# A change to a kernel

A Trainium2 kernel in raw Bass. Each change is traced through the code before it is run; then its result is given, and at the end why.

## The inputs

From the reference program:

~~~python
kernel_name = 'mk_macaron_d1_jaxref_r8_c2b3c5'
~~~

The reference program's inputs, by name, type and shape:

~~~text
L0_attn_x: float32 [16, 256, 128]
L0_attn_Wq: float32 [128, 128]
L0_attn_bq: float32 [128]
L0_attn_Wk: float32 [128, 128]
L0_attn_bk: float32 [128]
L0_attn_Wv: float32 [128, 128]
L0_attn_bv: float32 [128]
L0_attn_Wo: float32 [128, 128]
L0_attn_bo: float32 [128]
L0_ffn_w1_w: float32 [512, 128]
L0_ffn_w1_s: float32 [512]
L0_ffn_w2_w: float32 [512, 128]
L0_ffn_w2_s: float32 [512]
L0_ffn_h1_w: float32 [512, 512]
L0_ffn_h1_s: float32 [512]
L0_ffn_h2_w: float32 [512, 512]
L0_ffn_h2_s: float32 [512]
L0_ffn_w3_w: float32 [128, 512]
L0_ffn_w3_s: float32 [128]
~~~

## The kernel

This version passes the check below. Parts that the changes do not touch are left out, as marked.

~~~python
from contextlib import ExitStack
import concourse.bass as bass
from concourse import mybir
F32 = mybir.dt.float32
F32R = mybir.dt.float32r
I32 = mybir.dt.int32
ALU = mybir.AluOpType
ACT = mybir.ActivationFunctionType
AX = mybir.AxisListType
P = 128
BANKS = 8
TOK = 512
TT = TOK // P
HT = 4
SLOTS = 4
EPS = 1e-5
RSQRT_MAGIC = 0x5F3759DF
NEWTON = 3
HEADS, HD = 16, 8
PAIRS = HEADS // 2
SEQ = 256
SCALE = HD ** -0.5
# ... lines 23 to 29 stand in the diff
def macaron_kernel(nc, x, w_ffn, w_att, s12, sg, s3, bqk, bv, bo, eye, out):
    NT = x.shape[0] // P
    NB = NT // TT
    NP = NB // 2
    NBATCH = x.shape[0] // SEQ
# ... lines 35 to 41 stand in the diff
            return c.enter_context(nc.sbuf_tensor(name, shape, dt))
        def sem(name):
            return ctx.enter_context(nc.semaphore(name))
        bank = [ctx.enter_context(nc.psum_tensor(f"bank{i}", [P, 512], F32)) for i in range(BANKS)]
        X = sb("X", [P, NT, P])
        WH = sb("WH", [P, W_CHUNKS, 512], F32R)
        WL = sb("WL", [P, W_CHUNKS, 512], F32R)
        WA = sb("WA", [P, 4, P])
        S12 = sb("S12", [P, 2, HT])
        SG = sb("SG", [P, 2, HT])
# ... lines 52 to 55 left out
        BO = sb("BO", [1, P])
        EYE = sb("EYE", [P, P])
        ONES = sb("ONES", [P, 2 * SEQ])
# ... lines 59 to 64 left out
        half = sb("half", [P, 8], I32)
# ... lines 66 to 78 left out
        silu = sb("silu", [P, SLOTS, TOK], F32, ffn)
        full = sb("full", [P, SLOTS, TOK], F32, ffn)
# ... lines 81 to 83 left out
        yT = sb("yT", [P, 2, TOK], F32, ffn)
        ffn.close()
        att = ExitStack()
        QA, KA = [None] * 2, [None] * 2
# ... lines 88 to 94 stand in the diff
        o_sum = sb("o_sum", [P, 2, HEADS], F32, att)
        o_nat = sb("o_nat", [P, 2, P], F32, att)
        onT = sb("onT", [P, SEQ], F32, att)
        neg_max = sb("neg_max", [P, 2, HEADS], F32, att)
        m_parts = sb("m_parts", [HEADS, 2, SEQ], F32R, att)
        att.close()
        consts_in = sem("consts_in")
        x_in = sem("x_in")
        w_in = [sem(f"w_in{i}") for i in range(3)]
        ones_set = sem("ones_set")
        c15_set = sem("c15_set")
# ... lines 106 to 116 left out
        rstd_done = sem("rstd_done")
# ... lines 118 to 129 left out
        g_hi = sem("g_hi")
        g_lo = sem("g_lo")
        out_mm = sem("out_mm")
        y_scaled = sem("y_scaled")
# ... lines 134 to 142 stand in the diff
        k_mm = sem("k_mm")
        v_mm = sem("v_mm")
        q_hi = sem("q_hi")
        q_lo = sem("q_lo")
        k_hi = sem("k_hi")
        k_lo = sem("k_lo")
        v_set = sem("v_set")
        qk_written = sem("qk_written")
        qk_loaded = sem("qk_loaded")
        a_mm = sem("a_mm")
        max_done = sem("max_done")
        m_T = sem("m_T")
        m_hi = sem("m_hi")
        m_lo = sem("m_lo")
        m_loaded = sem("m_loaded")
        b_mm = sem("b_mm")
        exp_done = sem("exp_done")
        pv_mm = sem("pv_mm")
        o_out = sem("o_out")
# ... lines 162 to 167 left out
        att_added = sem("att_added")
        N_CONSTS = 11
        L2_LAST = HT * 2
        NORMS1 = NP + NPAIR - 1
        XN1 = NB + NPAIR
        L1_TILES = HT * 2
        HID_TILES = HT * 4
        block = ctx.enter_context(nc.Block())
# ... lines 176 to 181 stand in the diff
            eng.wait_ge(hid_mm, NP * HID_TILES - L2_LAST)
        @block.sync
        def _(sp):
            def weights(c):
                if c >= 3:
                    sp.wait_ge(w_lo, c - 2)
                sp.dma_start(raw[:, c % 3, :], w_ffn[:, c, :]).then_inc(w_in[c % 3], 16)
            def load_x(i):
                sp.dma_start(X[:, 8 * i:8 * i + 8, :], x_t[:, 8 * i:8 * i + 8, :]).then_inc(x_in, 16)
# ... lines 191 to 193 left out
            for dst, src in ((EYE[:, :], eye), (S12[:, :, :], s12), (SG[:, :, :], sg), (S3[:, :], s3),
                             (BQK[:, :], bqk), (BO[:, :], bo), (WA[:, :, :], w_att)):
                sp.dma_start(dst, src).then_inc(consts_in, 16)
            for t in range(TT):
                sp.dma_start(BV[:, t, :], bv.partition_broadcast(P)).then_inc(consts_in, 16)
            weights(2)
            for c in range(3, W_CHUNKS):
                weights(c)
# ... lines 202 to 229 stand in the diff
                    for c in range(2):
# ... lines 231 to 266 stand in the diff
            sp.wait_ge(stored, 16 * NP)
        @block.gpsimd
        def _(pool):
            pool.memset(C15[:, :], 1.5).then_inc(c15_set, 1)
            pool.memset(ONES[:, :], 1.0).then_inc(ones_set, 1)
            pool.wait_ge(c15_set, 1)
            def rsqrt_steps(n, base, width=8):
# ... lines 274 to 276 left out
                for it in range(NEWTON):
                    last = it == NEWTON - 1
                    for step in range(4):
                        if step == 0:
                            ins = pool.tensor_tensor(a, y, y, op=ALU.mult)
                        elif step == 1:
                            ins = pool.tensor_tensor(a, a, v, op=ALU.mult)
                        elif step == 2:
                            ins = pool.tensor_tensor(a, a, C15[:, 0:width], op=ALU.add)
                        else:
                            ins = pool.tensor_tensor(y, y, a, op=ALU.mult)
                        if last and step == 3:
                            ins.then_inc(rstd_done, 1)
                        else:
                            k += 1
                            ins.then_inc(newton_step, 1)
                            pool.wait_ge(newton_step, base + k)
            K = 4 * NEWTON - 1
            def norms(first, last, width):
# ... lines 296 to 308 stand in the diff
        def _(act):
# ... lines 310 to 316 stand in the diff
            def split_x(n, j):
                act.wait_ge(xT_done, n + 1)
                A.activation(x_hi[:, j, :], bank[6 + j][:, :], ACT.Copy).then_inc(xhi_done, 1)
            def layer1(n0, j, between={}):
                def hi(t):
                    act.wait_ge(h_full, n0 + t + 1)
                    A.activation(act_hi[0][:, j, t, :], silu[:, t, :], ACT.Copy).then_inc(h_hi, 1)
                for t in range(HT):
                    n = n0 + t
                    act.wait_ge(gate_mm, n + 1)
                    wait(act, h_lo, n - SLOTS + 1)
                    A.activation(silu[:, t, :], bank[t % 2][:, :], ACT.Silu,
                                 scale=S12[:, 0, t:t + 1]).then_inc(silu_done, 1)
# ... lines 330 to 334 left out
            def hidden(n0, layer, j):
                for t in range(HT):
                    n = n0 + t
                    act.wait_ge(hid_mm, n + 1)
                    act.wait_ge(g_lo, n + 1)
                    A.activation(full[:, t, :], bank[4 + t % 2][:, :], ACT.Gelu,
                                 scale=SG[:, layer, t:t + 1])
                    A.activation(act_hi[1 + layer][:, j, t, :], bank[4 + t % 2][:, :], ACT.Gelu,
                                 scale=SG[:, layer, t:t + 1]).then_inc(g_hi, 1)
            def output(n, j):
                act.wait_ge(out_mm, n + 1)
                A.activation(yT[:, j, :], bank[6 + j][:, :], ACT.Copy, scale=S3H[:, 0:1]).then_inc(y_scaled, 1)
            def x_to_sbuf(q):
                act.wait_ge(a_xT, q + 1)
# ... lines 349 to 355 stand in the diff
                A.activation(qk[:, 2, :], bank[6][:, :], ACT.Identity, bias=BQK[:, 1:2]).then_inc(k_hi, 1)
            def ffn_phase(f):
                t1, t2, nb = f * NB * HT, f * NP * HID_TILES, f * NB
                def body(i, more=True):
                    g = t2 + HID_TILES * i
# ... lines 361 to 363 left out
                    if into_att:
                        x_to_sbuf(0)
# ... lines 366 to 392 left out
                else:
                    layer1(t1, 0, {2: lambda: o_to_sbuf(NBATCH - 1)})
                    layer1(t1 + HT, 1)
                with act.Fori(0, NP - 1) as i:
                    body(i)
# ... lines 398 to 457 stand in the diff
            D = nc.vector
            D.sem_inc(g_lo, SLOTS)
            D.sem_inc(x_added, CREDIT)
            def weight_lo(c):
                dve.wait_ge(w_hi, c + 1)
                D.tensor_tensor(WL[:, c, :], raw[:, c % 3, :], WH[:, c, :].bitcast(F32), op=ALU.subtract)\
# ... lines 464 to 468 left out
            def norm_steps(n, tile0, width=8):
                def s_stats():
                    for t in range(width):
                        ins = D.bn_stats(stats[:, t, :], X[:, bass.ds(tile0 + t, 1), :])
                    ins.then_inc(stats_done, 1)
                def s_moments():
# ... lines 475 to 478 left out
                    ins.then_inc(moments_done, 1)
# ... lines 480 to 499 left out
            def low_x(n, j):
                dve.wait_ge(xhi_done, n + 1)
                D.tensor_tensor(x_lo[:, j, :], bank[6 + j][:, :], x_hi[:, j, :].bitcast(F32), op=ALU.subtract)\
                    .then_inc(xlo_done, 1)
# ... lines 504 to 533 left out
            def low_qk(q, c):
                hi, lo, b = ((q_hi, q_lo, 7), (k_hi, k_lo, 6))[c // 2]
                dve.wait_ge(hi, q + 1)
                D.scalar_tensor_tensor(out=qk[:, c + 1, :], in0=bank[b][:, :],
                                       scalar=BQK[:, c // 2:c // 2 + 1], in1=qk[:, c, :].bitcast(F32),
                                       op0=ALU.add, op1=ALU.subtract).then_inc(lo, 1)
            def set_v(q, par):
                dve.wait_ge(v_mm, q + 1)
                for t in range(TT):
                    ins = D.tensor_tensor(
                        V[par][:, t, 0:HEADS * VW].rearrange("p (h v) -> p h v", v=VW)[:, :, 0:HD],
                        bank[7][:, P * t:P * t + P].rearrange("p (h v) -> p h v", v=HD),
                        BV[:, t, :].rearrange("p (h v) -> p h v", v=HD), op=ALU.add)
                ins.then_inc(v_set, 1)
            def clear_v():
                for par in range(2):
                    D.memset(V[par][:, :, :], 0.0).then_inc(v_set, 1)
                dve.wait_ge(v_set, 2)
                for par in range(2):
                    ones_of = V[par][:, :, 0:HEADS * VW].rearrange("p t (h v) -> p t h v", v=VW)
# ... lines 554 to 566 stand in the diff
            def norm_o(b):
                for qt in range(2):
                    dve.wait_ge(o_tok, 2 * b + qt + 1)
                    D.reciprocal(o_sum[:, qt, :], o_of(qt)[:, :, HD]).then_inc(sums_inv, 1)
            def scale_o(b):
                for qt in range(2):
                    dve.wait_ge(sums_inv, 2 * b + qt + 1)
                    D.tensor_tensor(o_nat[:, qt, :].rearrange("p (h v) -> p h v", v=HD),
                                    o_of(qt)[:, :, 0:HD],
                                    o_sum[:, qt, :].unsqueeze(2).broadcast_to([P, HEADS, HD]),
                                    op=ALU.mult).then_inc(o_norm, 1)
            def add_att(b, tile0):
                dve.wait_ge(y_mm, b + 1)
                xs = X[:, bass.ds(tile0, 2), :]
                D.tensor_tensor(xs, bank[7][:, 0:SEQ].rearrange("p (t d) -> p t d", t=2), xs, op=ALU.add)\
                    .then_inc(att_added, 1)
            def ffn_phase(f):
# ... lines 584 to 619 left out
                if f == 0:
# ... lines 621 to 632 left out
                    D.tensor_scalar(S3H[:, :], S3[:, :], 0.5, None, ALU.mult).then_inc(s3_half, 1)
# ... lines 634 to 644 left out
                    D.tensor_copy(flag[:, :], bank[4][0:1, 0:1]).then_inc(flag_set, 1)
                else:
                    b = NBATCH - 1
                    layer1(t1, 0, {0: lambda: norm_o(b), 1: lambda: scale_o(b)})
                    layer1(t1 + HT, 1, {0: lambda: add_att(b, 2 * b)})
                with dve.Fori(0, NP - 1) as i:
# ... lines 651 to 692 stand in the diff
                    steps, norm = norm_steps(norm_of(q), 4 * q, 4), (norm_of(q), 4 * q, 4)
                elif not more:
# ... lines 695 to 702 stand in the diff
                att_body(2 * n, 0)
# ... lines 704 to 709 stand in the diff
            T = nc.tensor
            T.sem_inc(pv_mm, CREDIT)
            MM = T.matmul
            def split_mm(dst, w, xs, general):
# ... lines 714 to 716 left out
                for k, (a, b) in enumerate(todo):
                    ins = MM(dst, a, b, start=k == 0, stop=k == len(todo) - 1)
# ... lines 719 to 721 left out
            def layer1(n0, nblk, j, general, between={}):
                pe.wait_ge(xlo_done, nblk + 1)
                xs = [(x_hi[:, j, :], x_lo[:, j, :])]
                for t in range(HT):
                    n = n0 + t
                    wait(pe, silu_done, n - 1)
                    split_mm(bank[t % 2][:, :], [w_of(C_W1, t)], xs, general).then_inc(gate_mm, 1)
                    wait(pe, h_full, n - 1)
# ... lines 730 to 746 left out
            def transpose_x(nx, j):
# ... lines 748 to 750 left out
                ins.then_inc(xT_done, 1)
            def transpose_y(nblk, j):
                pe.wait_ge(y_scaled, nblk + 1)
                for t in range(TT):
                    ins = T.transpose(bank[6 + j][:, P * t:P * t + P], yT[:, j, P * t:P * t + P], EYE[:, :])
                ins.then_inc(y_back, 1)
            def transpose_att(q, t0):
                pe.wait_ge(xn_done, NB + q + 1)
                for t in range(TT):
                    ins = T.transpose(bank[6][:, P * t:P * t + P], xn[:, t0 + t, :], EYE[:, :])
                ins.then_inc(a_xT, 1)
            def project_q(q):
                pe.wait_ge(a_xT_sb, q + 1)
                MM(bank[7][:, :], WA[:, 0, :], xT[:, :], start=True, stop=True).then_inc(q_mm, 1)
            def project_k(q):
                pe.wait_ge(a_xT_sb, q + 1)
                MM(bank[6][:, :], WA[:, 1, :], xT[:, :], start=True, stop=True).then_inc(k_mm, 1)
            def project_v(q):
                for t in range(TT):
                    ins = MM(bank[7][:, P * t:P * t + P], xT[:, P * t:P * t + P], WA[:, 2, :],
# ... lines 771 to 810 stand in the diff
                                          EYE[:, :])
                    ins.then_inc(o_tok, 1)
            def transpose_o(b):
                pe.wait_ge(o_norm, 2 * b + 2)
                for qt in range(2):
                    ins = T.transpose(bank[6][:, P * qt:P * qt + P], o_nat[:, qt, :], EYE[:, :])
                ins.then_inc(on_T, 1)
            def project_out(b):
                pe.wait_ge(on_T_sb, b + 1)
                for qt in range(2):
                    dst = bank[7][:, P * qt:P * qt + P]
                    MM(dst, onT[:, P * qt:P * qt + P], WA[:, 3, :], start=True, stop=False)
                    ins = MM(dst, ONES[0:1, 0:P], BO[0:1, :], start=False, stop=True)
                ins.then_inc(y_mm, 1)
            def ffn_bodies(f, general):
                t1, t2, nb, nx = f * NB * HT, f * NP * HID_TILES, f * NB, f * XN1
                def body(i, more=True):
# ... lines 828 to 851 left out
                    else:
                        if into_att:
                            pe.wait_ge(q_lo, 1)
                            project_v(0)
                            pe.wait_ge(k_lo, 1)
                        else:
                            pe.wait_ge(x_added, nb + 2 * i + CREDIT)
                        output(nb + 2 * i, 0, g + 3 * HT, general)
                        if into_att:
                            pe.wait_ge(v_set, 4 + 1)
                        output(nb + 2 * i + 1, 1, g + 4 * HT, general)
                    transpose_y(nb + 2 * i, 0)
# ... lines 864 to 870 stand in the diff
                    layer1(t1, nb, 0, general,
                           {1: tokens, 2: lambda: transpose_o(b), 3: lambda: project_out(b)})
                    layer1(t1 + HT, nb + 1, 1, general)
                    pe.wait_ge(att_added, NBATCH)
                with pe.Fori(0, NP - 1) as i:
                    body(i)
                body(NP - 1, more=False)
            def ffn_phase(f, low_weights):
                if f == 0:
# ... lines 880 to 887 left out
                    MM(bank[4][0:1, 0:1], ONES[:, 0:1], lo_max[:, W_CHUNKS:W_CHUNKS + 1],
# ... lines 889 to 891 left out
                with pe.If_ne(low_weights, 0):
                    ffn_bodies(f, True)
                with pe.Else():
# ... lines 895 to 964 stand in the diff
                att_body(2 * n, 0)
# ... lines 966 to 971 stand in the diff
    import concourse.bacc as bacc
    from concourse.bass_utils import run_bass_kernel_spmd
    g = {k.removeprefix("L0_"): np.asarray(v) for k, v in inputs.items()}
    x = g["attn_x"]
    def columns(v):
# ... lines 977 to 991 stand in the diff
    }
    arrays = {k: np.ascontiguousarray(v) for k, v in arrays.items()}
    nc = bacc.Bacc("TRN2", target_bir_lowering=False, num_devices=1)
    args = {k: nc.dram_tensor(k, v.shape, F32, kind="ExternalInput").ap() for k, v in arrays.items()}
    out = nc.dram_tensor("out", arrays["x"].shape, F32, kind="ExternalOutput").ap()
    macaron_kernel(nc, out=out, **args)
    r = run_bass_kernel_spmd(nc, [arrays], core_ids=[0])
    return r.results[0]["out"].reshape(x.shape)
~~~

## The check

Each version is built for the chip and then run in the instruction-level simulator with its race detector on. The run must end, and the outputs must be finite and agree with the reference within bounds. A version can fail by a data race, a semaphore race, a deadlock, NaN or inf, wrong values, a read of memory that it has not written, or a refusal by the build. The simulator fills memory that was never written with NaN and refuses most reads of bytes that still belong to an earlier tile. The race detector takes semaphore waits and drains, with what follows from them, as order. Queue order serves between TensorE's matmuls and transposes, except in the row-tile case below; on another engine it does not order a compute instruction's write after an earlier compute instruction's read, whatever the distance. It also counts as data races, when nothing orders them, two engines on one PSUM bank and 32-partition quadrant, reads included; two matmuls from different row tiles of one tiling mode into one bank and quadrant; and two Pool instructions in which different Q7 cores both read or both write the same 16 partitions, the cores being counted from each operand's start partition. A wait on an engine's compute instruction covers its earlier compute instructions. Most reads of SBUF or PSUM bytes last written under another tensor's name are refused, padding included.

## Change 1, to the kernel above

~~~diff
--- before.py
+++ after.py
@@ -23,7 +23,9 @@
 VW = HD + 1
 VROW = 168
 UNITS = 16
-SKEW = 4
+GROUPS = 4
+SKEW = 7
+A_BANKS = (0, 1, 5) * 4 + (0, 1, 5, 1)
 CREDIT = 2
 W_CHUNKS = 11
 C_W1, C_W2, C_H1, C_H2, C_W3 = 0, 1, 2, 6, 10
@@ -35,7 +37,7 @@
     NPAIR = NBATCH // 2
     x_t = x.rearrange("(t p) d -> p t d", p=P)
     out_t = out.rearrange("(t p) d -> p t d", p=P)
-    qk_scratch = nc.dram_tensor("qk_scratch", (2, P, 4, 2 * SEQ), F32).ap()
+    qk_scratch = nc.dram_tensor("qk_scratch", (2, 2, 2, 2, HD, PAIRS, 2 * SEQ), F32).ap()
     ctx = ExitStack()
     with ctx:
         def sb(name, shape, dt=F32, c=ctx):
@@ -88,7 +90,7 @@
         qk = sb("qk", [P, 4, 2 * SEQ], F32R, att)
         V = [sb(f"V{i}", [P, TT, VROW], F32, att) for i in range(2)]
         for i in range(2):
-            KA[i] = sb(f"KA{i}", [P, HEADS, 2 * SEQ], F32R, att)
+            KA[i] = sb(f"KA{i}", [P, PAIRS, 2 * SEQ], F32R, att)
             QA[i] = sb(f"QA{i}", [P, PAIRS, 2 * SEQ], F32R, att)
         probs = sb("probs", [P, 8, 2 * SEQ], F32, att)
         oT = sb("oT", [P, 4, SEQ], F32, att)
@@ -134,9 +136,7 @@
         y_back = sem("y_back")
         x_added = sem("x_added")
         stored = sem("stored")
-        k_zero = sem("k_zero")
-        pads_in = sem("pads_in")
-        qa_cleared = sem("qa_cleared")
+        pads_in = [sem(f"pads_in{i}") for i in range(2)]
         a_xT = sem("a_xT")
         a_xT_sb = sem("a_xT_sb")
         q_mm = sem("q_mm")
@@ -176,6 +176,15 @@
         def wait(eng, s, v):
             if not isinstance(v, int) or v > 0:
                 eng.wait_ge(s, v)
+        def a_unit(u):
+            return u // 8, u // 2 % GROUPS, u % 2
+        def b_unit(v):
+            return v // 4, v // 2 % 2, v % 2
+        def in_step(u, prev, own=True):
+            at = [(0, u - SKEW)] if own else []
+            if prev:
+                at.append((1, u - SKEW + UNITS))
+            return [(d, v) for d, v in at if 0 <= v < UNITS + 3]
         def norm_of(q):
             return NP + q - 1
         def l2_over(eng):
@@ -202,28 +211,29 @@
                 if c % 3 == 0:
                     load_x(c // 3)
             def pad(par):
-                sp.wait_ge(k_zero, par + 1)
                 for s in range(2):
                     row = 64 * s + 32
-                    sp.dma_start(KA[par][row:row + 2, s:HEADS:2, :].bitcast(F32),
-                                 ONES[0:2, :].unsqueeze(1).broadcast_to([2, PAIRS, 2 * SEQ])).then_inc(pads_in, 16)
-                    sp.dma_start(QA[par][row:row + 32, :, :].bitcast(F32),
-                                 KA[par][64:96, 0:HEADS:2, :].bitcast(F32)).then_inc(pads_in, 16)
+                    sp.dma_start(KA[par][row:row + 2, :, :].bitcast(F32),
+                                 ONES[0:2, :].unsqueeze(1).broadcast_to([2, PAIRS, 2 * SEQ]))\
+                      .then_inc(pads_in[par], 16)
             def write_qk(q, par):
-                for c, lo in ((0, q_lo), (2, k_lo)):
+                for w, lo in ((0, q_lo), (1, k_lo)):
                     sp.wait_ge(lo, q + 1)
-                    sp.dma_start(qk_scratch[par][:, c:c + 2, :], qk[:, c:c + 2, :].bitcast(F32))\
-                      .then_inc(qk_written, 16)
+                    for s in range(2):
+                        sp.dma_start(qk_scratch[par, w, s].rearrange("c d hp t -> (d hp) c t"),
+                                     qk[64 * s:64 * s + 64, 2 * w:2 * w + 2, :].bitcast(F32))\
+                          .then_inc(qk_written, 16)
             def load_qk(q, par):
-                sp.wait_ge(qk_written, 32 * q + 32)
-                src = qk_scratch[par].rearrange("(hp s d) c t -> s c d hp t", s=2, d=HD)
+                sp.wait_ge(qk_written, 64 * q + 64)
                 for s in range(2):
-                    for r in range(4):
-                        row = 64 * s + HD * r
-                        sp.dma_start(QA[par][row:row + HD, :, :].bitcast(F32), src[s, r % 2])\
-                          .then_inc(qk_loaded, 16)
-                        sp.dma_start(KA[par][row:row + HD, s:HEADS:2, :].bitcast(F32), src[s, 2 + r // 2])\
-                          .then_inc(qk_loaded, 16)
+                    sp.dma_start(QA[par][64 * s:64 * s + 32, :, :].bitcast(F32).rearrange("r hp t -> r (hp t)"),
+                                 qk_scratch[par, 0, s].rearrange("c d hp t -> (c d) (hp t)").unsqueeze(0)
+                                 .broadcast_to([2, 2 * HD, PAIRS * 2 * SEQ])).then_inc(qk_loaded, 16)
+                    for c in range(2):
+                        row = 64 * s + 16 * c
+                        sp.dma_start(KA[par][row:row + 16, :, :].bitcast(F32).rearrange("r hp t -> r (hp t)"),
+                                     qk_scratch[par, 1, s, c].rearrange("d hp t -> d (hp t)").unsqueeze(0)
+                                     .broadcast_to([2, HD, PAIRS * 2 * SEQ])).then_inc(qk_loaded, 16)
             def place_max(b, par, bb):
                 sp.wait_ge(m_lo, b + 1)
                 for s in range(2):
@@ -231,36 +241,29 @@
                         row = 64 * s + 32 + c
                         sp.dma_start(QA[par][row:row + 1, :, SEQ * bb:SEQ * bb + SEQ].bitcast(F32),
                                      m_parts[s:HEADS:2, c, :].bitcast(F32)).then_inc(m_loaded, 16)
+            l2_over(sp)
+            pad(0)
             write_qk(0, 0)
+            load_qk(0, 0)
             sp.wait_ge(g_lo, NP * HID_TILES + SLOTS)
-            pad(0)
-            load_qk(0, 0)
+            pad(1)
             write_qk(1, 1)
-            sp.wait_ge(out_mm, NB)
-            pad(1)
             load_qk(1, 1)
-            place_max(0, 0, 0)
-            def att_body(i, par, ahead=True, more=True):
+            def att_body(i, par, first=False, ahead=True, load=True):
+                place_max(2 * i, par, 0)
+                if not first and load:
+                    sp.wait_ge(b_mm, 2 * UNITS * i)
+                    load_qk(i + 1, 1 - par)
                 place_max(2 * i + 1, par, 1)
                 if ahead:
                     write_qk(i + 2, par)
-                if more:
-                    place_max(2 * i + 2, 1 - par, 0)
-                if ahead:
-                    sp.wait_ge(b_mm, 2 * UNITS * (i + 1))
-                    for s in range(2):
-                        row = 64 * s + 32
-                        sp.dma_start(QA[par][row:row + 2, :, :].bitcast(F32),
-                                     KA[par][row + 2:row + 4, s:HEADS:2, :].bitcast(F32))\
-                          .then_inc(qa_cleared, 16)
-                    load_qk(i + 2, par)
-            att_body(0, 0)
+            att_body(0, 0, first=True)
             att_body(1, 1)
             with sp.Fori(1, NPAIR // 2 - 1) as n:
                 att_body(2 * n, 0)
                 att_body(2 * n + 1, 1)
             att_body(NPAIR - 2, 0, ahead=False)
-            att_body(NPAIR - 1, 1, ahead=False, more=False)
+            att_body(NPAIR - 1, 1, ahead=False, load=False)
             with sp.Fori(0, NP) as i:
                 sp.wait_ge(x_added, NB + 2 * i + 2 + CREDIT)
                 sp.dma_start(out_t[:, bass.ds(8 * i, 8), :], X[:, bass.ds(8 * i, 8), :]).then_inc(stored, 16)
@@ -296,13 +299,6 @@
                 with pool.Fori(first, last) as n:
                     rsqrt_steps(n, K * n, width)
             norms(0, NP + 1, 8)
-            pool.wait_ge(rstd_done, NP + 1)
-            l2_over(pool)
-            pool.memset(KA[0][:, :, :].bitcast(F32), 0.0).then_inc(k_zero, 1)
-            pool.wait_ge(k_zero, 1)
-            pool.wait_ge(g_lo, NP * HID_TILES + SLOTS)
-            pool.memset(KA[1][:, :, :].bitcast(F32), 0.0).then_inc(k_zero, 1)
-            pool.wait_ge(k_zero, 2)
             norms(NP + 1, NORMS1, 4)
             norms(NORMS1, NORMS1 + NP, 8)
         @block.scalar
@@ -310,7 +306,6 @@
             A = nc.scalar
             A.sem_inc(g_hi, CREDIT)
             A.sem_inc(exp_done, CREDIT)
-            A.sem_inc(o_out, CREDIT)
             def weight_hi(c):
                 act.wait_ge(w_in[c % 3], 16 * (c // 3 + 1))
                 A.activation(WH[:, c, :], raw[:, c % 3, :], ACT.Copy).then_inc(w_hi, 1)
@@ -349,7 +344,7 @@
                 A.activation(xT[:, :], bank[6][:, :], ACT.Copy).then_inc(a_xT_sb, 1)
             def high_q(q):
                 act.wait_ge(q_mm, q + 1)
-                wait(act, qk_written, 32 * q)
+                wait(act, qk_written, 64 * q)
                 A.activation(qk[:, 0, :], bank[7][:, :], ACT.Identity, bias=BQK[:, 0:1]).then_inc(q_hi, 1)
             def high_k(q):
                 act.wait_ge(k_mm, q + 1)
@@ -398,60 +393,58 @@
                 body(NP - 1, more=False)
             act.wait_ge(consts_in, 16 * N_CONSTS)
             ffn_phase(0)
-            def exp_unit(b, u):
-                n = UNITS * b + u
-                act.wait_ge(b_mm, n + 1)
-                act.wait_ge(pv_mm, 4 * b + u // 4 - 2 + 1 + CREDIT)
-                A.activation(probs[:, u % 8, :], bank[2 + u % 2][:, :], ACT.Exp, scale=SCALE)\
+            def exp_unit(b, v):
+                act.wait_ge(b_mm, UNITS * b + v + 1)
+                act.wait_ge(pv_mm, GROUPS * b + v // 4 - 2 + 1 + CREDIT)
+                A.activation(probs[:, v % 8, :], bank[2 + v % 2][:, :], ACT.Exp, scale=SCALE)\
                     .then_inc(exp_done, 1)
-            def evacuate_o(b, g):
-                act.wait_ge(pv_mm, 4 * b + g + 1 + CREDIT)
-                A.activation(oT[:, g, :], bank[4 + g % 2][:, 0:SEQ], ACT.Copy).then_inc(o_out, 1)
+            def evacuate_o(b, half):
+                act.wait_ge(pv_mm, GROUPS * b + 2 * half + 2 + CREDIT)
+                A.activation(oT[:, 2 * half:2 * half + 2, :], bank[4][:, :], ACT.Copy).then_inc(o_out, 1)
             def split_max(b):
                 act.wait_ge(m_T, b + 1)
                 wait(act, m_loaded, 64 * b)
-                A.activation(m_parts[:, 0, :], bank[7][0:HEADS, 0:SEQ], ACT.Copy).then_inc(m_hi, 1)
+                A.activation(m_parts[:, 0, :], bank[6][0:HEADS, 0:SEQ], ACT.Copy).then_inc(m_hi, 1)
             def o_to_sbuf(b):
                 act.wait_ge(on_T, b + 1)
                 A.activation(onT[:, :], bank[6][:, 0:SEQ], ACT.Copy).then_inc(on_T_sb, 1)
-            def attend(b, more=True, before=True, ahead=None, last=False):
-                for u in range(UNITS + SKEW):
-                    if u == 2 and before:
-                        evacuate_o(b - 1, 3)
-                    if u == 7 and before:
+            def attend(b, prev=True, own=True, steps=UNITS, ahead=None):
+                for u in range(steps):
+                    for d, v in in_step(u, prev, own):
+                        if v < UNITS:
+                            exp_unit(b - d, v)
+                        if v == 11:
+                            evacuate_o(b - d, 0)
+                        if v == UNITS + 2:
+                            evacuate_o(b - d, 1)
+                    if u == 1 and own:
+                        split_max(b)
+                    if u == 4 and ahead is not None:
+                        x_to_sbuf(ahead)
+                    if u == 6 and ahead is not None:
+                        high_q(ahead)
+                    if u == 7 and ahead is not None:
+                        high_k(ahead)
+                    if u == SKEW + 7 and own and prev:
                         o_to_sbuf(b - 1)
-                    if u >= SKEW:
-                        v = u - SKEW
-                        exp_unit(b, v)
-                        if v >= 7 and (v - 7) % 4 == 0:
-                            evacuate_o(b, (v - 7) // 4)
-                    if ahead is not None and u == 11:
-                        x_to_sbuf(ahead)
-                    if ahead is not None and u == 13:
-                        high_q(ahead)
-                    if ahead is not None and u == 14:
-                        high_k(ahead)
-                    if last and u == 14:
-                        act.wait_ge(qk_written, 32 * NPAIR)
+                    if u == 3 and not own:
+                        act.wait_ge(qk_written, 64 * NPAIR)
                         split_x(NB, 0)
                         split_x(NB + 1, 1)
-                    if u == 18 and more:
-                        split_max(b + 1)
             x_to_sbuf(1)
             high_q(1)
             high_k(1)
-            split_max(0)
-            def att_body(i, ahead=True, more=True, first=False):
-                attend(2 * i, before=not first)
-                attend(2 * i + 1, more=more, ahead=i + 2 if ahead else None, last=not more)
+            def att_body(i, ahead=True, first=False):
+                attend(2 * i, prev=not first)
+                attend(2 * i + 1, ahead=i + 2 if ahead else None)
             att_body(0, first=True)
             att_body(1)
             with act.Fori(1, NPAIR // 2 - 1) as n:
                 att_body(2 * n)
                 att_body(2 * n + 1)
             att_body(NPAIR - 2, ahead=False)
-            att_body(NPAIR - 1, ahead=False, more=False)
-            evacuate_o(NBATCH - 1, 3)
+            att_body(NPAIR - 1, ahead=False)
+            attend(NBATCH, own=False, steps=SKEW + 3)
             ffn_phase(1)
         @block.vector
         def _(dve):
@@ -554,13 +547,13 @@
                     D.memset(ones_of[:, :, :, HD:VW], 1.0).then_inc(v_set, 1)
             def max_unit(b, u):
                 dve.wait_ge(a_mm, UNITS * b + u + 1)
-                qt, hp = u // PAIRS, u % PAIRS
-                D.tensor_reduce(neg_max[:, qt, 2 * hp:2 * hp + 2],
-                                bank[u % 2][:, :].rearrange("p (h k) -> p h k", h=2), axis=AX.X,
+                qt, j, s = a_unit(u)
+                D.tensor_reduce(neg_max[:, qt, 4 * j + s:4 * j + 4:2],
+                                bank[A_BANKS[u]][:, :].rearrange("p (h k) -> p h k", h=2), axis=AX.X,
                                 op=ALU.max, negate=True).then_inc(max_done, 1)
             def low_max(b):
                 dve.wait_ge(m_hi, b + 1)
-                D.tensor_tensor(m_parts[:, 1, :], bank[7][0:HEADS, 0:SEQ], m_parts[:, 0, :].bitcast(F32),
+                D.tensor_tensor(m_parts[:, 1, :], bank[6][0:HEADS, 0:SEQ], m_parts[:, 0, :].bitcast(F32),
                                 op=ALU.subtract).then_inc(m_lo, 1)
             def o_of(qt):
                 return bank[6 + qt][:, :].rearrange("p (h v) -> p h v", v=32)
@@ -651,42 +644,38 @@
                     body(i)
                 body(NP - 1, more=False)
             ffn_phase(0)
-            def attend(b, more=True, before=True, steps=(), norm=None, ahead=None, v_pair=None):
-                for u in range(UNITS + SKEW):
-                    if more and u < UNITS:
+            def attend(b, prev=True, prev2=True, more=True, steps=(), norm=None, ahead=None, v_pair=None):
+                for u in range(UNITS):
+                    if more:
                         max_unit(b + 1, u)
-                    if u == 2 and norm is not None:
+                    if u == 1 and prev2:
+                        add_att(b - 2, 2 * b - 4)
+                    if u == 2:
+                        low_max(b)
+                    if u == 3 and norm is not None:
                         n, tile0, width = norm
                         normalise(n, tile0, 0)
                         if width > 4:
                             normalise(n, tile0 + 4, 4)
-                    if u == 4 and before:
+                    if u == 6 and v_pair is not None:
+                        set_v(*v_pair)
+                    if u == 7 and ahead is not None:
+                        low_qk(ahead, 0)
+                    if u == 8 and ahead is not None:
+                        low_qk(ahead, 2)
+                    if u >= 7:
+                        for step in steps[u - 7:u - 6]:
+                            step()
+                    if u == SKEW + 5 and prev:
                         norm_o(b - 1)
-                    if u == 5 and before:
+                    if u == SKEW + 6 and prev:
                         scale_o(b - 1)
-                    if u == 11 and before:
-                        add_att(b - 1, 2 * b - 2)
-                    if u >= 9:
-                        for step in steps[u - 9:u - 8]:
-                            step()
-                    if u == 14 and ahead is not None:
-                        low_qk(ahead, 0)
-                    if u == 15 and ahead is not None:
-                        low_qk(ahead, 2)
-                    if u == 14 and v_pair is not None:
-                        set_v(*v_pair)
-                    if u == 18 and more:
-                        low_max(b + 1)
-                if not more:
-                    low_x(NB, 0)
-                    low_x(NB + 1, 1)
             for u in range(UNITS):
                 max_unit(0, u)
                 if u == 5:
                     low_qk(1, 0)
                 if u == 6:
                     low_qk(1, 2)
-            low_max(0)
             def att_body(i, par, ahead=True, more=True, first=False):
                 if ahead:
                     q = i + 2
@@ -695,8 +684,9 @@
                     steps, norm = norm_steps(NORMS1, 0), (NORMS1, 0, 8)
                 else:
                     steps, norm = (), None
-                attend(2 * i, before=not first, steps=steps, v_pair=(i + 1, 1 - par) if more else None)
-                attend(2 * i + 1, more=more, norm=norm, ahead=i + 2 if ahead else None)
+                attend(2 * i, prev=not first, prev2=not first, steps=steps,
+                       v_pair=(i + 1, 1 - par) if more else None)
+                attend(2 * i + 1, prev2=not first, more=more, norm=norm, ahead=i + 2 if ahead else None)
             att_body(0, 0, first=True)
             att_body(1, 1)
             with dve.Fori(1, NPAIR // 2 - 1) as n:
@@ -704,6 +694,9 @@
                 att_body(2 * n + 1, 1)
             att_body(NPAIR - 2, 0, ahead=False)
             att_body(NPAIR - 1, 1, ahead=False, more=False)
+            add_att(NBATCH - 2, 2 * NBATCH - 4)
+            low_x(NB, 0)
+            low_x(NB + 1, 1)
             ffn_phase(1)
         @block.tensor
         def _(pe):
@@ -771,40 +764,43 @@
                              start=True, stop=True)
                 ins.then_inc(v_mm, 1)
             def max_scores(b, par, bb, u):
-                qt, hp = u // PAIRS, u % PAIRS
-                wait(pe, max_done, UNITS * b + u - 1)
-                for s in range(2):
-                    ins = MM(bank[u % 2][:, SEQ * s:SEQ * s + SEQ],
-                             QA[par][:, hp, SEQ * bb + P * qt:SEQ * bb + P * qt + P],
-                             KA[par][:, 2 * hp + s, SEQ * bb:SEQ * bb + SEQ], start=True, stop=True)
+                qt, j, s = a_unit(u)
+                ahead = next(d for d in range(1, UNITS) if A_BANKS[u - d] == A_BANKS[u])
+                wait(pe, max_done, UNITS * b + u - ahead + 1)
+                rows = slice(64 * s, 64 * s + 32)
+                for i in range(2):
+                    ins = MM(bank[A_BANKS[u]][:, SEQ * i:SEQ * i + SEQ],
+                             QA[par][rows, 2 * j + i, SEQ * bb + P * qt:SEQ * bb + P * qt + P],
+                             KA[par][rows, 2 * j + i, SEQ * bb:SEQ * bb + SEQ], start=True, stop=True)
                 ins.then_inc(a_mm, 1)
-            def scores(b, par, bb, u):
-                hp, kt = u // 2, u % 2
-                pe.wait_ge(exp_done, UNITS * b + u - 1 + CREDIT)
-                for s in range(2):
-                    ins = MM(bank[2 + u % 2][:, SEQ * s:SEQ * s + SEQ],
-                             KA[par][:, 2 * hp + s, SEQ * bb + P * kt:SEQ * bb + P * kt + P],
-                             QA[par][:, hp, SEQ * bb:SEQ * bb + SEQ], start=True, stop=True)
+            def scores(b, par, bb, v):
+                j, kt, s = b_unit(v)
+                pe.wait_ge(exp_done, UNITS * b + v - 1 + CREDIT)
+                rows = slice(64 * s, 64 * s + 34)
+                for i in range(2):
+                    ins = MM(bank[2 + v % 2][:, SEQ * i:SEQ * i + SEQ],
+                             KA[par][rows, 2 * j + i, SEQ * bb + P * kt:SEQ * bb + P * kt + P],
+                             QA[par][rows, 2 * j + i, SEQ * bb:SEQ * bb + SEQ], start=True, stop=True)
                 ins.then_inc(b_mm, 1)
-            def weigh(b, par, bb, g):
-                pe.wait_ge(exp_done, UNITS * b + 4 * g + 4 + CREDIT)
-                pe.wait_ge(o_out, 4 * b + g - 1 + CREDIT)
-                for kt in range(2):
-                    for h in range(4):
-                        col = VW * (4 * g + h)
-                        slot = (4 * g + 2 * (h // 2) + kt) % 8
-                        ins = MM(bank[4 + g % 2][32 * h:32 * h + 32, 0:SEQ],
-                                 V[par][:, 2 * bb + kt, col:col + 32],
-                                 probs[:, slot, SEQ * (h % 2):SEQ * (h % 2) + SEQ],
-                                 start=kt == 0, stop=kt == 1, tile_position=(0, 32 * h))
-                ins.then_inc(pv_mm, 1)
+            def weigh(b, par, bb, g, kt):
+                pe.wait_ge(exp_done, UNITS * b + 4 * g + 2 * kt + 2 + CREDIT)
+                if kt == 0 and g % 2 == 0:
+                    wait(pe, o_out, 2 * b + g // 2)
+                for h in range(4):
+                    col = VW * (4 * g + h)
+                    ins = MM(bank[4][32 * h:32 * h + 32, SEQ * (g % 2):SEQ * (g % 2) + SEQ],
+                             V[par][:, 2 * bb + kt, col:col + 32],
+                             probs[:, (4 * g + 2 * kt + h % 2) % 8, SEQ * (h // 2):SEQ * (h // 2) + SEQ],
+                             start=kt == 0, stop=kt == 1, tile_position=(0, 32 * h))
+                if kt == 1:
+                    ins.then_inc(pv_mm, 1)
             def max_rows(b):
                 pe.wait_ge(max_done, UNITS * b + UNITS)
                 for qt in range(2):
-                    ins = T.transpose(bank[7][0:HEADS, P * qt:P * qt + P], neg_max[:, qt, :], EYE[:, :])
+                    ins = T.transpose(bank[6][0:HEADS, P * qt:P * qt + P], neg_max[:, qt, :], EYE[:, :])
                 ins.then_inc(m_T, 1)
             def tokens_of_o(b):
-                pe.wait_ge(o_out, 4 * b + 4 + CREDIT)
+                pe.wait_ge(o_out, 2 * b + 2)
                 for qt in range(2):
                     for g in range(4):
                         ins = T.transpose(bank[6 + qt][:, P * g:P * g + P], oT[:, g, P * qt:P * qt + P],
@@ -864,7 +860,6 @@
                     transpose_y(nb + 2 * i + 1, 1)
                 if f == 1:
                     b = NBATCH - 1
-                    weigh(b, 1, 1, 3)
                     def tokens():
                         pe.wait_ge(xlo_done, NB + 2)
                         tokens_of_o(b)
@@ -895,70 +890,71 @@
                     ffn_bodies(f, False)
             low_weights = T.alloc_register("low_weights")
             ffn_phase(0, low_weights)
-            def attend(b, pair, par, bb, more=True, before=True, ahead=None, v_pair=None):
+            def attend(b, pair, par, bb, prev=True, prev2=True, own=True, more=True, steps=UNITS,
+                       ahead=None, v_pair=None):
                 npar, nbb = (par, 1) if bb == 0 else (1 - par, 0)
+                ppar, pbb = (par, 0) if bb == 1 else (1 - par, 1)
                 if more and nbb == 0:
-                    pe.wait_ge(pads_in, 64 * (npar + 1))
-                    pe.wait_ge(qk_loaded, 256 * (pair + 2))
-                    if not (isinstance(pair, int) and pair == 0):
-                        pe.wait_ge(qa_cleared, 32 * pair)
-                for u in range(UNITS + SKEW):
-                    if more and u < UNITS:
+                    pe.wait_ge(pads_in[npar], 32)
+                    pe.wait_ge(qk_loaded, 96 * (pair + 2))
+                for u in range(steps):
+                    if more:
                         max_scores(b + 1, npar, nbb, u)
-                    if u == 1 and before:
-                        weigh(b - 1, *((1 - par, 1) if bb == 0 else (par, 0)), 3)
-                    if u == 3 and before:
-                        pe.wait_ge(m_lo, b + 1)
-                        tokens_of_o(b - 1)
-                    if u == 6 and before:
-                        transpose_o(b - 1)
-                    if u == 9 and before:
-                        project_out(b - 1)
-                    if u == 10 and ahead is not None:
-                        transpose_att(ahead, 0)
-                    if u == 12 and ahead is not None:
-                        pe.wait_ge(att_added, b)
-                        project_q(ahead)
-                    if u == 13 and ahead is not None:
-                        project_k(ahead)
-                    if u == 13 and v_pair is not None:
-                        if before:
-                            pe.wait_ge(att_added, b)
-                        project_v(v_pair)
-                    if u == 12 and not more:
-                        pe.wait_ge(att_added, b)
+                    for d, v in in_step(u, prev, own):
+                        at = (b - d, par, bb) if d == 0 else (b - d, ppar, pbb)
+                        if d == 0 and v == 0:
+                            pe.wait_ge(m_loaded, 64 * (b + 1))
+                        if v < UNITS:
+                            scores(*at, v)
+                        if v >= 4 and v % 4 == 0:
+                            weigh(*at, v // 4 - 1, 0)
+                        if v >= 6 and v % 4 == 2:
+                            weigh(*at, v // 4 - 1, 1)
+                    if u == 0 and prev2:
+                        project_out(b - 2)
+                    if u == 1 and own:
+                        if not prev2:
+                            pe.wait_ge(m_lo, b) if prev else pe.wait_ge(k_lo, 2)
+                        max_rows(b)
+                    if u == 2 and not own:
+                        pe.wait_ge(att_added, b - 1)
                         transpose_x(XN1, 0)
                         transpose_x(XN1 + 1, 1)
-                    if u == SKEW:
-                        pe.wait_ge(m_loaded, 64 * (b + 1))
-                    if u >= SKEW:
-                        v = u - SKEW
-                        scores(b, par, bb, v)
-                        if v >= 5 and (v - 5) % 4 == 0:
-                            weigh(b, par, bb, (v - 5) // 4)
-                    if u == UNITS + 1 and more:
-                        if v_pair is not None:
+                    if u == 4 and ahead is not None:
+                        pe.wait_ge(m_lo, b + 1)
+                        transpose_att(ahead, 0)
+                    if u == 5 and v_pair is not None:
+                        pe.wait_ge(att_added, b - 1) if prev2 else pe.wait_ge(q_lo, 2)
+                        project_v(v_pair)
+                    if u == 6 and ahead is not None:
+                        pe.wait_ge(att_added, b - 1) if prev2 else pe.wait_ge(v_set, 4 + 2)
+                        project_q(ahead)
+                    if u == 7 and ahead is not None:
+                        project_k(ahead)
+                    if u == SKEW + 4 and own and prev:
+                        if ahead is not None:
+                            pe.wait_ge(k_lo, ahead + 1)
+                        elif v_pair is not None:
                             pe.wait_ge(v_set, 4 + v_pair + 1)
-                        elif ahead is not None:
-                            pe.wait_ge(q_lo, ahead + 1)
                         else:
-                            pe.wait_ge(att_added, b)
-                        max_rows(b + 1)
+                            pe.wait_ge(att_added, b - 1)
+                            pe.wait_ge(m_lo, b + 1)
+                        tokens_of_o(b - 1)
+                    if u == SKEW + 7 and own and prev:
+                        transpose_o(b - 1)
             pe.wait_ge(x_added, NB + CREDIT)
             transpose_att(1, 4)
-            pe.wait_ge(pads_in, 64)
-            pe.wait_ge(qk_loaded, 256)
+            pe.wait_ge(pads_in[0], 32)
+            pe.wait_ge(qk_loaded, 96)
             for u in range(UNITS):
                 max_scores(0, 0, 0, u)
                 if u == 2:
                     project_q(1)
                 if u == 3:
                     project_k(1)
-            pe.wait_ge(q_lo, 2)
-            max_rows(0)
             def att_body(i, par, ahead=True, more=True, first=False):
-                attend(2 * i, i, par, 0, before=not first, v_pair=i + 1 if more else None)
-                attend(2 * i + 1, i, par, 1, more=more, ahead=i + 2 if ahead else None)
+                attend(2 * i, i, par, 0, prev=not first, prev2=not first, v_pair=i + 1 if more else None)
+                attend(2 * i + 1, i, par, 1, prev2=not first, more=more, ahead=i + 2 if ahead else None)
             att_body(0, 0, first=True)
             att_body(1, 1)
             with pe.Fori(1, NPAIR // 2 - 1) as n:
@@ -966,6 +962,7 @@
                 att_body(2 * n + 1, 1)
             att_body(NPAIR - 2, 0, ahead=False)
             att_body(NPAIR - 1, 1, ahead=False, more=False)
+            attend(NBATCH, NPAIR, 0, 0, own=False, more=False, steps=SKEW + 3)
             ffn_phase(1, low_weights)
 def kernel(**inputs):
     import numpy as np
@@ -977,15 +974,18 @@
         return v.reshape(-1, P).T
     def k_major(w):
         return w.T.reshape(-1, P, w.shape[0]).transpose(1, 0, 2)
+    def by_pair(v):
+        return np.moveaxis(v.reshape(*v.shape[:-1], PAIRS, 2, HD), -3, -1).reshape(v.shape)
     ffn = [k_major(g[n]).reshape(P, -1, 512) for n in ("ffn_w1_w", "ffn_w2_w", "ffn_h1_w", "ffn_h2_w", "ffn_w3_w")]
     arrays = {
         "x": x.reshape(-1, P),
         "w_ffn": np.concatenate(ffn, axis=1),
-        "w_att": np.stack([g["attn_" + n].T for n in ("Wq", "Wk", "Wv", "Wo")], axis=1),
+        "w_att": np.stack([by_pair(g["attn_" + n].T) for n in ("Wq", "Wk")]
+                          + [g["attn_" + n].T for n in ("Wv", "Wo")], axis=1),
         "s12": np.stack([columns(g["ffn_w1_s"]), columns(g["ffn_w2_s"])], axis=1),
         "sg": np.stack([columns(g["ffn_h1_s"]), columns(g["ffn_h2_s"])], axis=1),
         "s3": columns(g["ffn_w3_s"]),
-        "bqk": np.stack([g["attn_bq"], g["attn_bk"]], axis=1),
+        "bqk": np.stack([by_pair(g["attn_bq"]), by_pair(g["attn_bk"])], axis=1),
         "bv": g["attn_bv"],
         "bo": g["attn_bo"].reshape(1, P),
         "eye": np.eye(P, dtype=np.float32),
~~~

### Trace

1. The hunks in order.
- Constants: SKEW 7, GROUPS 4, and A_BANKS, a 16-entry table over banks 0, 1, 5.
- The DRAM scratch is reshaped to (par, q/k, s, hi/lo, d, hp, t).
- KA shrinks to PAIRS slices, 32 KiB to 16 KiB per buffer.
- Semaphores k_zero and qa_cleared go, and pads_in is split in two.
- Helpers a_unit, b_unit, in_step, which let batch tails run into the next batch.
- SP: pads, write_qk (64 per pair), load_qk (96 per pair), place_max order.
- Pool: both KA memsets go.
- ACT: o_out loses its credit, evacuate_o reads the whole of bank 4, split_max moves to bank 6 at u = 1, and a tail attend(NBATCH) is added.
- DVE: max_unit banks and columns, low_max in bank 6 at u = 2, later norm_o, scale_o and add_att.
- PE: max_scores with 32 rows, scores with 34 rows, weigh per kt, max_rows moved from u = 17 of the previous batch to u = 1 of its own.
- Host: by_pair permutes Wq, Wk, bq and bk.

2. Head order. by_pair puts axis s first, then d, then hp. Partition 64s + 8d + hp therefore holds head 2hp + s, dim d. write_qk splits a 64-row slice into (d hp), which agrees. QA rows 64s..64s+31 are hi, lo, hi, lo. KA rows are hi, hi, lo, lo. All four products are present.

3. Pads and zeroes. Are unwritten KA or QA rows read, now that the memset is gone? max_scores reads rows 64s..64s+31, all loaded. scores reads 64s..64s+33: KA rows 32 and 33 of each half come from the ones pad, and the matching QA rows come from place_max behind `pe.wait_ge(m_loaded, 64 * (b + 1))`. Nothing unwritten is read.

4. Counts. A pair has 2 writes × 2 halves × 16 = 64 on qk_written. load_qk has 2 × (1 + 2) × 16 = 96. place_max adds 4 × 16 = 64 per batch. Pads give 32 per buffer. The wait constants match.

5. Aliasing. KA0 plus QA0 now fill the 32 KiB that the old KA0 alone held, and SP first writes there behind l2_over, the old memset's main gate. KA1 begins where old QA0 did, behind the same g_lo wait. The FFN layout lines are left out, so the later buffers cannot be placed exactly. Their first writes follow PE's `x_added` wait.

6. A banks. For u = 0 the previous user of bank 0 is index 12, so ahead = 4 and the wait is 16b - 3, the count after unit 12 of the preceding batch. u = 1 gives ahead 2 and 16b, unit 15. u = 2 gives ahead 4 and 16b - 1, unit 14. u = 15 gives ahead 2 and 16b + 14, unit 13. Each reuse, including a row-tile change from rows 0 to rows 64, waits for the reader. In scores, bank 2 + v % 2 always has s = v % 2, one row tile.

7. Weigh and probs. Unit v = 4g + 2kt + s stores two pair slices. Head 4g + h has s = h % 2 and i = h // 2, which is the slot and column that weigh uses. weigh(g, 0) comes at v = 4g + 4 and weigh(g, 1) at 4g + 6, before weigh(g + 1, 0) at 4g + 8, so no open accumulation is cut by the next start. exp v = 8 waits for pv_mm 4b + 1 + CREDIT, group 0.

8. Evacuation. Half 0 waits for groups 0 and 1, and PE's g = 2 start waits for o_out 2b + 1. Half 1 of b - 1 is evacuated at u = 9, before own g = 0 at u = 11. oT is overwritten only after a pv_mm count that PE issues after tokens_of_o of the preceding batch, and matmuls complete in order by the Trainium skill's TensorE page. The output view is [P, 2, 256] and the input [P, 512], equal in element count. The Trainium skill does not say whether the builder wants equal shapes.

9. max_rows moved. It reads `neg_max[:, qt, :]` for both qt, behind `pe.wait_ge(max_done, UNITS * b + UNITS)`. neg_max is still one buffer `[P, 2, HEADS]` with no batch index. DVE in attend(b) runs max_unit(b + 1, u), which writes `neg_max[:, qt, 4 * j + s:4 * j + 4:2]`. Can units 0 and 1 of b + 1 write before the transpose of b reads?

10. First trip, b = 0. PE finishes max_scores(0, 0..15), so a_mm = 16. In attend(0), u = 0 issues max_scores(1, 0) and a_mm becomes 17. u = 1 issues max_scores(1, 1), a_mm 18, then waits for k_lo 2 and calls max_rows(0), which waits for max_done 16. DVE, after max_unit(0, 15), goes straight to max_unit(1, 0), whose only wait is a_mm ≥ 17. It writes neg_max[:, 0, 0] and [:, 0, 2]. max_unit(1, 1) waits for a_mm ≥ 18 and writes columns 1 and 3. Both increments are posted by matmuls ahead of the transpose. DVE waits for nothing that max_rows(0) signals until low_max(0) at u = 2 through m_hi, after these two writes.

11. Could PE have waited the other way? max_scores(1, 0) and (1, 1) wait for max_done 13 and 16. The first count beyond 16 is reached by max_unit(1, 0), and max_scores(1, 3), which would wait for 17, comes after the transpose. So neither read-before-write nor write-before-read is ordered. A middle trip repeats it: m_lo ≥ b covers low_max(b - 1) only, and that precedes max_unit(b + 1, 0) in DVE order. For the last batch more is false and no such writes exist. The removed placement, max_rows(b + 1) at u = 17 after all sixteen max_scores, ordered later writes through the next a_mm; that order is gone for two units.

12. Bank 6 for max_rows. At b = 0 the K of pair 1 is read before k_lo 2. Later, m_lo follows from norm and projection waits. m_T, m_hi and m_lo then order split and low reads. m_parts is guarded by `m_loaded, 64 * b`. These close.

13. Weighing. The neg_max conflict lies on every schedule from batch 0: a DVE write and a PE read of the same bytes with no path between them. A wrong maximum would largely cancel in softmax, so values may survive, but the race detector should object. The remaining doubts are a builder refusal over the mixed activation shapes or the DMA views, which no printed line establishes. The forecast is a data race on neg_max.

Verdict before the run: it fails with a data race (chance of passing: 8 in 100).

### Result

The version failed with a data race.

~~~text
RaceCondition: Single-core race (core 0)
READ(neg_max) without proper synchronization with prior op WRITE(neg_max) which is DVE instruction #343, but this READ is only synchronized with DVE instructions through #342.
Prior Instruction I-2598 : DVE TensorReduce wait:S[a_mm]>=17 out=[dt.float32@neg_max_set:[[32, 128], [2, 2]]] in=[dt.float32@bank0_set:[[512, 128], [256, 2], [1, 256]]] op=AluOpType.max axis=AxisListType.X negate=True  update:S[max_done]++1
Current Instruction I-5399 :  PE Matmult wait:S[max_done]>=16 out=[dt.float32@bank6_set:[[512, 16], [1, 128]]] in=[dt.float32@EYE_set:[[128, 128], [1, 128]], dt.float32@neg_max_set:[[32, 128], [1, 16]]] start_tensor_calc=True stop_tensor_calc=True is_transpose=True tile_size=(128, 32) tile_position=(0, 0) 
~~~

## Trying a fix

Steps 10 and 11 found it: I-2598 is `max_unit(1, 0)`, I-5399 the transpose in `max_rows(0)`. DVE needs an `m_T` wait. Same slip: `set_v` overwrites `V[1 - par]` before the previous batch's last `weigh` reads it at u = 9; `pv_mm` must gate it.

~~~diff
--- before.py
+++ after.py
@@ -648,4 +648,6 @@
                 for u in range(UNITS):
                     if more:
+                        if u == 0:
+                            dve.wait_ge(m_T, b + 1)
                         max_unit(b + 1, u)
                     if u == 1 and prev2:
@@ -658,5 +660,6 @@
                         if width > 4:
                             normalise(n, tile0 + 4, 4)
-                    if u == 6 and v_pair is not None:
+                    if u == 9 and v_pair is not None:
+                        dve.wait_ge(pv_mm, GROUPS * b + CREDIT)
                         set_v(*v_pair)
                     if u == 7 and ahead is not None:
~~~

`m_T` reaches b + 1 only after both transposes, and PE issues them needing no max unit of b + 1, so no cycle. `pv_mm` reaches 4b + CREDIT at u = 9; PE asks for `v_set` first at u = 11, when its max scores need units only through 8. No space is added. The remaining risk is another tail overlap, aliasing in left-out layout lines, or a list of norm steps longer than the nine slots from u = 7. Chance of passing: 77 in 100.

The patched version passed the check.

The run confirms that the patched version passes every check in the simulator; it was not run on a chip. The patch cures the `neg_max` fault with one wait per batch. It gives up the overlap of the first two reduces with `max_rows(b)`, and `set_v` runs later. Moving `project_out(b - 2)` and `max_rows(b)` before `max_scores(b + 1, ...)` could also serve. The `V` hunk was not tested alone. "`v_set` first at u = 11" fails in `attend(0)`: there the first wait is in `attend(1)` at u = 6.

## Why change 1 failed

A read and a later write of the same bytes on two engines need a semaphore path. The Trainium skill's overview says engines synchronise only through semaphores and unsynchronised access is a real hazard, so a chip could read the wrong batch's maxima (not run). Before the change `max_rows(b + 1)` followed all its own max scores and preceded the first of batch b + 2, so the next `a_mm` ordered later writes. The change puts the first two max scores of the next batch ahead of `max_rows(b)`, and their `a_mm` counts release the writes too early. `V` falls under the same rule.

The trace in hindsight. The forecast was right, and steps 9 to 11 decided it.

Step 11 is false in "A middle trip repeats it: m_lo ≥ b covers low_max(b - 1)". That wait stands under `if not prev2`, so a middle trip skips it; the race remains.

Step 13 is false in "The remaining doubts are a builder refusal". `V` was open too: from i = 1 nothing in the failing version orders `set_v` in `attend(2 * i)` after `weigh` group 3 of batch 2i - 1, which reads the same buffer. No run reported this race. The patched version orders the pair by `pv_mm`. Step 7 never tested it.

The simulated run settles the builder doubt of steps 8 and 13. Step 5 rested partly on left-out lines.

To carry over. When a software pipeline moves a consumer later or lets a batch's tail run into the next, check every buffer it reads that is reused meanwhile (here among others `neg_max`, and `V` for the late `weigh`) for the next write, and find a path of waits that leads to the writer from that read or from a later compute instruction of the same engine.
